# A change to a kernel

A Trainium2 kernel in raw Bass. Each change is traced through the code before it is run; then its result is given, and at the end why.

## The inputs

From the reference program:

~~~python
kernel_name = 'mk_perceiver_d2_seqx_r8_e2c65c'
~~~

The reference program's inputs, by name, type and shape:

~~~text
x: float32 [4, 128, 128]
ctx_1024: float32 [4, 2048, 128]
L0_xattn_Wq: float32 [128, 128]
L0_xattn_bq: float32 [128]
L0_xattn_Wk: float32 [128, 128]
L0_xattn_bk: float32 [128]
L0_xattn_Wv: float32 [128, 128]
L0_xattn_bv: float32 [128]
L0_xattn_Wo: float32 [128, 128]
L0_xattn_bo: float32 [128]
L0_attn_W_in: float32 [128, 512]
L0_attn_conv_w: float32 [256, 1, 4]
L0_attn_conv_b: float32 [256]
L0_attn_W_x: float32 [256, 40]
L0_attn_W_dt: float32 [8, 256]
L0_attn_b_dt: float32 [256]
L0_attn_A_log: float32 [256, 16]
L0_attn_D: float32 [256]
L0_attn_W_out: float32 [256, 128]
L0_ffn_w_gate: float32 [512, 128]
L0_ffn_w_up: float32 [512, 128]
L0_ffn_w_down: float32 [128, 512]
L1_xattn_Wg: float32 [128, 128]
L1_xattn_bg: float32 [128]
L1_xattn_Wo: float32 [128, 128]
L1_xattn_bo: float32 [128]
L1_attn_w_qkv: float32 [384, 128]
L1_attn_w_proj: float32 [128, 128]
L1_attn_b_proj: float32 [128]
L1_attn_rel_bias_table: float32 [32, 16]
L1_ffn_W1: float32 [512, 128]
L1_ffn_b1: float32 [512]
L1_ffn_W2: float32 [128, 512]
L1_ffn_b2: float32 [128]
~~~

## The kernel

This version passes the check below. Parts that the changes do not touch are left out, as marked.

~~~python
from contextlib import ExitStack
import concourse.bass as bass
from concourse import mybir
ALU = mybir.AluOpType
ACT = mybir.ActivationFunctionType
F32 = mybir.dt.float32
BF16 = mybir.dt.bfloat16
AX = mybir.AxisListType.X
P = 128
NB = 4
D = 128
T = NB * P
NH, HD = 16, 8
HG = 4
# ... lines 15 to 17 left out
DH = 2
NS = 16
DTR = 8
CONV = 4
INNER = 512
IC = INNER // P
# ... lines 24 to 31 left out
BC = 2 * NS
DBC = 3 * BC + DTR
EARLY = [("x", T), ("ident", P), ("wqT", D), ("wkT", D), ("wvT", D)]
COLS = [("bq", 1), ("bk", 1), ("bv", 1), ("head_mask", HG), ("conv_b", DH), ("b_dt", DH), ("d_skip", DH),
        ("a_log", DH * NS), ("b1", IC), ("bg", 1), ("one_hot", BC), ("woT", D), ("head_rows", D)]
LATE = [("w_in", 4 * P), ("w_x", DH * DBC), ("w_dt", DH * P), ("w_out", DH * D), ("w_gateT", INNER),
        ("w_upT", INNER), ("w_downT", INNER), ("w1T", INNER), ("w2T", INNER), ("wgT", D), ("wo1", D),
        ("wqkvT", 3 * D), ("w_projT", D), ("bias_table", NH), ("bias_hot", 2 * P)]
ROWS = ["bo0", "bo1", "b_proj", "b2"]
LAG = 2
RING = 5
INVERSE, INVERSE_T, VALUES, SCALE, PROJECT, ADD, RSTD, NORM, TURN = 6, 7, 8, 9, 10, 11, 11, 12, 13
def due(t, stage):
# ... lines 45 to 51 stand in the diff
FILLS = {"early_in": 20, "bc_parts": 16, "hidden": 12, "hidden_rest": 12, "swiglu_out": 4}
SSM_GROUPS = [(0, 2, [(1, 0), (1, 2 * P)], (0, 0)), (2, 3, [(2, 0), (2, P)], (2, 2 * P)),
              (3, 4, [(3, 0), (5, 0)], (4, 0))]
def places(fields):
    at, out = 0, {}
    for name, width in fields:
        out[name] = (at, at + width)
        at += width
    return out, at
def two_layers(nc, early, cols, late, rows, ctx_T, taps, ctx, out):
    st = ExitStack()
    with st:
        def sb(name, shape, dt=F32):
            return st.enter_context(nc.sbuf_tensor(name, shape, dt))
        def sem(name):
            return st.enter_context(nc.semaphore(name))
# ... lines 68 to 78 left out
        def L(name):
            return late_sb[:, la[name][0]:la[name][1]]
        def row(name):
            return rows_sb[:, ROWS.index(name), :]
        ident = E("ident")
# ... lines 84 to 87 left out
        bias_dram = nc.dram_tensor("bias_scratch", (NH, P * (REL + 2)), F32)
        X = [E("x").rearrange("p (b d) -> p b d", b=NB)]
        X += [sb(f"x{i}", [P, NB, D])[:, :, :] for i in range(1, 7)]
        xb = sb("xb", [P, NB, D])
# ... lines 92 to 96 left out
        xn_T = sb("xn_T", [P, T])
# ... lines 98 to 101 left out
        one_hot_b = sb("one_hot_b", [P, BC], BF16)
        v_T = sb("v_T", [P, P])
        k_T = sb("k_T", [P, T])
        v_heads = sb("v_heads", [P, NB, HG, NG, HG, HD])
        neg_max = sb("neg_max", [P, 4, HG])
        probs = sb("probs", [P, 4, HG, P])
# ... lines 108 to 114 left out
        def turn(branch, shape, dt=F32, at=None):
            size = 1
            for n in shape:
                size *= n
            words = size if dt == F32 else size // 2
            at = used.get(branch, 0) if at is None else at
            used[branch] = at + words
            assert used[branch] <= REGION, (branch, used[branch])
            flat = region[:, at:at + words]
            if dt != F32:
                flat = flat.bitcast(dt)
            if len(shape) == 1:
                return flat
            names = "abcdef"[:len(shape)]
            return flat.rearrange(f"p ({' '.join(names)}) -> p {' '.join(names)}", **dict(zip(names, shape)))
        decay = turn("ssm", [NDA, T])
        wz = turn("heads", [2, HG, NG, HG, HD], at=used["ssm"])
        u = turn("ssm", [DH, T])
        gate = turn("ssm", [DH, T])
        bc_parts = sb("bc_parts", [3 * BC, T], BF16)
        delta = turn("ssm", [DH, T])
        du = turn("ssm", [DH, T])
        a_neg = sb("a_neg", [P, DH, NS])
        loop_at = used["ssm"]
        w_tap = turn("ssm", [CONV, DH * P])
        xn_pad = turn("ssm", [NB, CONV - 1 + P])
        used["ssm"] = loop_at + 4 * T
        sp = turn("ssm", [DH, 3, T])
# ... lines 143 to 155 stand in the diff
        w_tmp = sb("w_tmp", [P, INNER])
        q_heads = turn("heads", [HG, T], at=8960)
        probs_T = turn("heads", [2 * NG, HG, P])
        w_names = ["w_gateT", "w_upT", "w_downT", "w1T", "w2T"]
        wq = [sb(f"wq_{n}", [P, INNER], BF16) for n in w_names]
        w_pair = sb("w_pair", [2, 1])
        w_diag = sb("w_diag", [2, 2])
        q_abs = sb("q_abs", [P, NB])
        q_step = sb("q_step", [P, NB])
        q_inv = sb("q_inv", [P, NB])
        q_mul = sb("q_mul", [P, NB])
        q_gate = sb("q_gate", [P, NB])
        q_up = sb("q_up", [P, NB])
        q_rnd = turn("swiglu", [NB, D])
        xq = sb("xq", [P, NB, D], BF16)
        xq_T = sb("xq_T", [P, T], BF16)
        sw = turn("swiglu", [NB, INNER])
        hid = turn("swiglu", [NB, INNER])
# ... lines 174 to 178 left out
        h_rnd = turn("swiglu", [NB, INNER])
        hq = turn("swiglu", [NB, INNER], BF16)
        hq_T = turn("swiglu", [NB, IC, P], BF16)
        neg_biased = turn("self", [3, HG, P])
# ... lines 183 to 190 left out
        p2 = turn("gated", [2, 4, 512])
        p2_T = turn("gated", [4, 4, P])
        mix_T = turn("gated", [2, P])
        g_T = turn("gated", [T])
        rel_bias = turn("gated", [NH, P])
        ext = sb("ext", [P, 2, 2, IC])
        ext_row = sb("ext_row", [2 * IC, 2])
        ident_255 = sb("ident_255", [2 * IC, 2 * IC])
        neg_round = sb("neg_round", [P, 1])
        rng = sb("rng", [P, 2, 2])
        zs = sb("zs", [P, 2, 8])
        t1 = turn("mlp", [T])
        t2 = turn("mlp", [T])
        h_T = turn("mlp", [IC, T])
        h_r1 = turn("mlp", [IC, T])
        h_r2 = turn("mlp", [IC, T])
# ... lines 207 to 217 stand in the diff
            return bank[b - 2][:, 0:P]
        def sums_bank(v):
            return bank[2 if v == 2 * NB - 1 else 7]
        def turned_xn(n, b):
            at = bank[[7 - b % 2 * 4, 6 if b else 7, 5 + b % 2, 7 if b == 3 else b][n]]
            return at[:, 3 * P:4 * P] if n == 1 else at[:, b * P:b * P + P]
        def turned_xq(b):
            return bank[0 if b % 2 else 7][:, 0:P // 2].bitcast(BF16)
        def kv_bank(v, i):
            return bank[4 if v == 0 and i == 1 else 6]
        def v_tok_at(v):
            return bank[6 if v else 4][:, 2 * P:3 * P]
        names = """taps_in early_in cols_in late_in rows_in bias_out bias_in stored consts ones_set eps_set act_step dve_step
# ... lines 231 to 237 stand in the diff
        S = {n: sem("s_" + n) for n in names}
# ... lines 239 to 244 stand in the diff
        @block.sync
        def _(sp_):
            sp_.dma_start(early_sb[:, :], early).then_inc(S["early_in"], 16)
            for half, here in ((slice(0, NC // 2), ctx_T_in[0]), (slice(NC // 2, NC), ctx_T_rest_in)):
                sp_.dma_start(ctx_T_sb[:, 0, half, :], ctx_T[0][:, half, :]).then_inc(here, 16)
            sp_.dma_start(cols_sb[:, :], cols).then_inc(S["cols_in"], 16)
            for b in range(1, NB):
                sp_.dma_start(ctx_T_sb[:, b, :, :], ctx_T[b]).then_inc(ctx_T_in[b], 16)
            sp_.dma_start(rows_sb[:, :, :].rearrange("p r d -> p (r d)"),
                          rows.partition_broadcast(P)).then_inc(S["rows_in"], 16)
            sp_.dma_start(late_sb[:, :], late).then_inc(S["late_in"], 16)
# ... lines 256 to 261 stand in the diff
            sp_.dma_start(skewed, bias_vec[:, None, 0:REL].to_broadcast([NH, P, REL])).then_inc(S["bias_out"], 16)
            sp_.wait_ge(S["bias_out"], 16)
            sp_.wait_ge(S["x_ready"], 3 * NB)
            by_query = bass.AP(bias_dram, P - 1, [[REL + 1, P], [P * (REL + 2), NH], [1, P]])
            sp_.dma_start(rel_bias[:, :, :], by_query).then_inc(S["bias_in"], 16)
            for b in (0, 2):
                sp_.wait_ge(S["x_ready"], 5 * NB + b + 1)
                sp_.dma_start(out[b], X[6][:, b, :]).then_inc(S["stored"], 16)
            sp_.wait_ge(S["stored"], 16 * NB)
        @block.gpsimd
        def _(pool):
# ... lines 273 to 279 left out
            done(pool.memset(v_heads[:, :, :, :, :, :].rearrange("p b j g k d -> p (b j g k d)"), 0.0), "pads")
            done(pool.memset(xn_pad[:, :, 0:CONV - 1], 0.0), "pads")
            done(pool.memset(decay[:, :, 0:T:P], 0.0), "pads")
            pool.wait_ge(S["early_in"], 16)
            for i, name in enumerate(("wkT", "wvT")):
# ... lines 285 to 287 left out
            def add_bias(i, name):
# ... lines 289 to 293 left out
                done(pool.tensor_tensor(xb[:, :, :], X[i], row(name)[:, None, :].to_broadcast([P, NB, D]), ALU.add),
# ... lines 295 to 298 left out
            for j in range(CONV):
                done(pool.tensor_tensor(w_tap[:, j, :], L("w_in")[:, 0:DH * P], w_tap[:, j, :], ALU.mult), "w_tap")
            pool.wait_ge(S["w_scaled"], 1)
            def quantise_weight(i):
# ... lines 303 to 305 left out
                link(pool.tensor_scalar(w_tmp[:, :], L(w_names[i]), w_inv[:, i:i + 1], ROUND, ALU.mult, ALU.add))
                link(pool.tensor_scalar(w_tmp[:, :], w_tmp[:, :], ROUND + top_q, ROUND - top_q, ALU.min, ALU.max))
                done(pool.tensor_scalar(wq[i][:, :], w_tmp[:, :], -ROUND, 1.0, ALU.add, ALU.mult), "w_quant")
            for i in range(3):
                quantise_weight(i)
            pool.wait_ge(S["dt_base"], 1)
            pool.wait_ge(S["sp_exp"], DH)
            done(pool.tensor_tensor(delta[:, 1, :], du[:, 1, :], sp[:, 1, 1, :], ALU.add), "delta_rest")
            pool.wait_ge(S["delta_rest"], 1)
            pool.wait_ge(S["u"], DH * len(SSM_GROUPS))
            done(pool.tensor_tensor(du[:, 1, :], delta[:, 1, :], u[:, 1, :], ALU.mult), "du_rest")
# ... lines 317 to 326 stand in the diff
            add_bias(4, "b_proj")
            add_bias(5, "b2")
        @block.scalar
        def _(act):
            steps = [0]
            def link(ins):
                done(ins, "act_step")
                steps[0] += 1
                act.wait_ge(S["act_step"], steps[0])
            def rsqrt_var(i, b):
                act.wait_ge(S["ln_mv"], NB * i + b + 1)
                link(act.activation(lnv[:, b:b + 1], mv[:, b, 1:2], ACT.Ln, bias=eps_col[:, :]))
                done(act.activation(rstd[:, b:b + 1], lnv[:, b:b + 1], ACT.Exp, scale=-0.5), "ln_rstd")
            def copy_xn_T(n, b):
                act.wait_ge(S["xnT"], NB * n + b + 1)
                dst = xn_pad[:, b, CONV - 1:] if n == 1 else xn_T[:, b * P:b * P + P]
                if n == 1:
                    act.wait_ge(S["pads"], 2)
                done(act.activation(dst, turned_xn(n, b), ACT.Copy), "xnT_sb")
            def keys(v):
                act.wait_ge(S["kv_ps"], 2 * v + 2 if v else 1)
                done(act.activation(k_T[:, v * P:v * P + P], bank[6][:, 0:P], ACT.Identity, bias=C("bk")), "k_sb")
# ... lines 349 to 367 left out
            def heads_out(v):
# ... lines 369 to 371 left out
                done(act.activation(o_T[:, :], bank[5][:, 0:P], ACT.Copy), "o_sb")
            def self_keys(b):
                act.wait_ge(S["kv_ps"], 2 * NB + 1 + b // (NB - 1))
                done(act.activation(k_T[:, b * P:b * P + P], bank[6][:, b * P:b * P + P], ACT.Copy), "k_sb")
            def attention(ph):
                for t in range(STEPS[ph]):
                    if ph == 0 and t % NG == 3 and t // NG + 1 < NB:
                        keys(t // NG + 1)
                    if t < 4 * NB:
# ... lines 381 to 388 left out
                        for j in range(HG):
                            h = HG * g + j
                            ins = act.activation(probs[:, w % 4, j, :], src[:, j, :], ACT.Exp,
                                                 bias=neg_max[:, w % 4, j:j + 1], scale=1.0 if ph == 0 else -1.0,
                                                 accum_out=row_sum[:, v % 2, h:h + 1])
                        done(ins, "probs")
# ... lines 395 to 406 left out
                    if ph == 1 and t in (1, 4, LAST_QK + 1):
                        self_keys((1, 4, LAST_QK + 1).index(t) + 1)
# ... lines 409 to 423 left out
            done(act.activation(one_hot_b[:, :], C("one_hot", 0, BC), ACT.Copy), "consts")
            done(act.activation(ident_b[:, :], ident, ACT.Copy), "consts")
            done(act.activation(ident_255[:, :], ident[0:2 * IC, 0:2 * IC], ACT.Copy, scale=INV255), "consts")
            a_rates = a_neg[:, :, :].rearrange("p a n -> p (a n)")
            link(act.activation(a_rates, C("a_log", 0, DH * NS), ACT.Exp))
            done(act.activation(a_rates, a_rates, ACT.Copy, scale=-1.0), "a_neg")
            attention(0)
            channel_inputs(0)
            channel_inputs(1)
            gates(0)
            gates(1)
            channel_inputs(2)
            gates(2)
            for hf in range(DH):
# ... lines 438 to 443 stand in the diff
                act.wait_ge(S["dt_ps"], hf + 1)
                done(act.activation(sp[:, hf, 0, :], bank[4 + hf][:, :], ACT.Abs, bias=C("b_dt", hf)), "sp_abs")
            for hf in range(DH):
# ... lines 447 to 477 stand in the diff
                    act.wait_ge(S["state"], k - NDA + 1)
                dst = decay[:, k % NDA, :].rearrange("p (b t) -> p b t", b=NB)[:, :, 1:]
# ... lines 480 to 493 stand in the diff
            for b in range(NB):
                act.wait_ge(S["q_mul"], b // 2 + 1)
                done(act.activation(q_rnd[:, b, :], xn[:, b, :], ACT.Identity, scale=q_mul[:, b:b + 1],
                                    bias=round_col[:, :]), "q_rnd")
            def copy_xq_T(b):
                act.wait_ge(S["xqT"], b + 1)
                done(act.activation(xq_T[:, b * P:b * P + P], turned_xq(b), ACT.Copy), "xqT_sb")
            def silu(b):
                act.wait_ge(S["q_gate"], 1)
                act.wait_ge(S["gate_ps"], b + 1)
                done(act.activation(sw[:, b, :], bank[1 + b % 2][:, :], ACT.Silu, scale=q_gate[:, b:b + 1]), "silu")
# ... lines 505 to 508 left out
            def copy_hq_T(b):
                act.wait_ge(S["hqT"], b + 1)
                done(act.activation(hq_T[:, b].rearrange("p c t -> p (c t)"),
                                    bank[5 + b % 2][:, 0:256].bitcast(BF16), ACT.Copy), "hqT_sb")
# ... lines 513 to 529 left out
            def copy_g(b):
                act.wait_ge(S["g_ps"], b + 1)
                done(act.activation(g_T[:, b * P:b * P + P], bank[4 + b % 2][:, b * P:b * P + P], ACT.Copy),
# ... lines 533 to 545 left out
            def copy_mix(b):
# ... lines 547 to 549 left out
                done(act.activation(mix_T[:, b % 2, :], bank[6][:, (b % 2) * P:(b % 2) * P + P], ACT.Copy), "mix_sb")
# ... lines 551 to 572 left out
            for b in (2, 3):
                act.wait_ge(S["xn"], 5 * NB + b + 1)
                done(act.activation(X[5][:, b, :], late_proj(b), ACT.Copy), "x_ready")
# ... lines 576 to 586 left out
            for b in (1, 3):
                act.wait_ge(S["x_ready"], 5 * NB + b + 1)
                act.dma_start(out[b], X[6][:, b, :]).then_inc(S["stored"], 16)
        @block.vector
        def _(dve):
# ... lines 592 to 602 left out
            def moments(i, b):
                if i:
                    dve.wait_ge(S["x_ready"], NB * (i - 1) + b + 1)
                link(dve.bn_stats(stats[:, b, :], X[i][:, b, :]))
                done(dve.bn_aggr(mv[:, b, :], stats[:, b, :]), "ln_mv")
            def normed(i, b):
                dve.wait_ge(S["ln_rstd"], NB * i + b + 1)
                done(dve.tensor_scalar(xn[:, b, :], X[i][:, b, :], mv[:, b, 0:1], rstd[:, b:b + 1],
                                       ALU.subtract, ALU.mult), "xn")
            def place_values(b, src):
                own = bass.AP(v_heads, b * HG * NG * HG * HD,
# ... lines 614 to 618 left out
            def reduce_weight(i):
                dve.wait_ge(S["late_in"], 16)
                done(dve.tensor_reduce(w_red[:, i:i + 1], L(w_names[i]), AX, ALU.add if i < 3 else ALU.max,
                                       apply_absolute_value=True), "w_red")
            def weight_sums():
# ... lines 624 to 626 left out
                link(dve.tensor_scalar(w_scale[:, 0:3], bank[6][:, 0:3], 1.0 / (INNER * D), 1e-5, ALU.mult, ALU.max))
                done(dve.tensor_scalar(w_diag[:, :], ident[0:2, 0:2], w_pair[:, 0:1], None, ALU.mult), "w_diag")
            def weight_inverses():
                dve.wait_ge(S["w_all"], 1)
                link(dve.tensor_scalar(w_scale[:, 3:5], bank[6][:, 8:10], INV127, 1e-8, ALU.mult, ALU.max))
                done(dve.reciprocal(w_inv[:, :], w_scale[:, :]), "w_scaled")
            def queries(ph, b):
# ... lines 634 to 636 left out
                q = bank[5][:, None, cols].to_broadcast([P, HG, P])
                mask = C("head_mask", 0, HG)[:, :, None].to_broadcast([P, HG, P])
                if ph == 0:
                    ins = dve.scalar_tensor_tensor(q_heads[:, :, cols], q, C("bq"), mask, ALU.add, ALU.mult)
                else:
                    ins = dve.tensor_tensor(q_heads[:, :, cols], q, mask, ALU.mult)
# ... lines 643 to 649 left out
            def scaled(v):
# ... lines 651 to 654 left out
                done(dve.tensor_tensor(attn_T[:, v % 2, :], o_T[:, :], sums_bank(v)[:, P:2 * P], ALU.mult), "attn")
            def inverse(v):
                dve.wait_ge(S["probs"], 4 * v + 4)
# ... lines 658 to 669 left out
            def attention(ph):
                i_out = 1 if ph == 0 else 5
                for t in range(STEPS[ph]):
                    if t < 4 * NB:
                        w = ph * 16 + t
                        b, g = t // NG, t % NG
                        if ph == 0 and t == 3:
                            dve.wait_ge(S["pads"], 1)
# ... lines 678 to 680 left out
                        if ph == 0:
                            if w >= 4:
                                dve.wait_ge(S["probs"], w - 3)
                            done(dve.tensor_reduce(neg_max[:, w % 4, :], src, AX, ALU.max, negate=True), "neg_max")
                        else:
                            dve.wait_ge(S["bias_in"], 16)
                            dve.wait_ge(S["probs"], w - 2)
# ... lines 688 to 693 left out
                    if t in query_steps:
                        queries(ph, query_steps.index(t) + 1)
# ... lines 696 to 704 left out
                    if due(t, ADD) is not None:
# ... lines 706 to 709 left out
                        done(dve.tensor_tensor(X[i_out][:, b, :], bank[5][:, 2 * P:3 * P], xb[:, b, :], ALU.add),
# ... lines 711 to 739 left out
            def affine_bounds(i, w):
                z = zs[:, i, :]
                at = mark(dve.tensor_scalar(z[:, 7:8], rng[:, i, 1:2], z[:, 1:2], 255.0, ALU.mult, ALU.mult))
                done(dve.tensor_tensor(z[:, 5:6], z[:, 0:1], w_scale[:, w:w + 1], ALU.mult), "z_out")
                after(at)
                link(dve.tensor_scalar(z[:, 2:3], z[:, 7:8], ROUND, ROUND, ALU.add, ALU.max))
                link(dve.tensor_scalar(z[:, 6:7], z[:, 2:3], ROUND + 255.0, -1.0, ALU.min, ALU.mult))
                mark(dve.tensor_scalar(z[:, 3:4], z[:, 6:7], 2.0 * ROUND, None, ALU.add))
                link(dve.tensor_scalar(z[:, 4:5], z[:, 6:7], 2.0 * ROUND, 255.0, ALU.add, ALU.add))
            done(dve.memset(eps_col[:, :], EPS), "eps_set")
            link(dve.memset(round_col[:, :], ROUND))
            link(dve.memset(neg_round[:, :], -ROUND))
            dve.wait_ge(S["early_in"], 16)
            moments(0, 0)
            moments(0, 1)
            normed(0, 0)
            moments(0, 2)
            normed(0, 1)
            moments(0, 3)
            queries(0, 0)
# ... lines 760 to 765 stand in the diff
                done(dve.tensor_copy(bc_parts[0:end, :], bc_rest[0:end, :]), "bc_parts")
                dve.wait_ge(S["bc_parts"], 1 if end > BC else 2)
            for hf in range(DH):
                dve.wait_ge(S["sp_abs"], hf + 1)
                ins = dve.tensor_scalar(du[:, hf, :], bank[4 + hf][:, :], C("b_dt", hf), 0.0, ALU.add, ALU.max)
            done(ins, "dt_base")
            dve.wait_ge(S["dt_base"], 1)
            dve.wait_ge(S["sp_exp"], 1)
            done(dve.tensor_tensor(delta[:, 0, :], du[:, 0, :], sp[:, 0, 1, :], ALU.add), "delta")
            dve.wait_ge(S["delta"], 1)
            dve.wait_ge(S["u"], DH * (len(SSM_GROUPS) - 1) + 1)
# ... lines 777 to 787 stand in the diff
            for k in range(NS * DH):
                if k == 1:
                    drive(2)
                    dve.wait_ge(S["du_rest"], 1)
                    drive(1)
                if k >= 2 and k + 1 < NS * DH and (k + 1) // DH not in BY_PE:
                    drive(k + 1)
                if k // DH in BY_PE:
                    dve.wait_ge(S["drive_pe"], DH * BY_PE.index(k // DH) + k % DH + 1)
                else:
                    dve.wait_ge(S["drive"], 3 if k == 1 else drives_before(k) + 1)
                dve.wait_ge(S["decay"], k + 1)
                if k >= 3:
                    dve.wait_ge(S["read"], k - 2)
                done(dve.tensor_tensor_scan(state[:, k % 3, :], decay[:, k % NDA, :], bank[3 + k % 3][:, :], 0.0,
# ... lines 803 to 811 stand in the diff
                dve.wait_ge(S["y"], DH * (NS - 1) + hf + 1)
                done(dve.tensor_tensor(y2[:, hf, :], bank[6 + hf][:, :], gate[:, hf, :], ALU.mult), "y2")
            for b in range(NB):
                dve.wait_ge(S["out_ps"], b + 1)
                done(dve.tensor_tensor(X[2][:, b, :], bank[b][:, 0:P], X[1][:, b, :], ALU.add), "x_ready")
                moments(2, b)
            def token_steps(src, size, step, inv, mul, pair, ready, between=()):
                cols = slice(2 * pair, 2 * pair + 2)
                between = list(between) + [None] * 3
                at = mark(dve.tensor_reduce(size[:, cols], src[:, cols, :], AX, ALU.max, apply_absolute_value=True))
                if between[0]:
# ... lines 823 to 832 left out
                done(dve.tensor_scalar(mul[:, cols], inv[:, cols], 127.0, None, ALU.mult), ready)
# ... lines 834 to 841 left out
            done(dve.tensor_scalar(q_gate[:, :], q_step[:, :], w_scale[:, 0:1], INV127, ALU.mult, ALU.mult), "q_gate")
            link(dve.tensor_scalar(q_up[:, :], q_step[:, :], w_scale[:, 1:2], INV127, ALU.mult, ALU.mult))
# ... lines 844 to 846 left out
            def hidden(b):
                dve.wait_ge(S["silu"], b + 1)
                dve.wait_ge(S["up_ps"], b + 1)
                done(dve.scalar_tensor_tensor(hid[:, b, :], bank[3 + b % 2][:, :], q_up[:, b:b + 1], sw[:, b, :],
                                              ALU.mult, ALU.mult), "hid")
# ... lines 852 to 861 left out
            link(dve.tensor_scalar(h_out[:, :], h_step[:, :], w_scale[:, 2:3], INV127, ALU.mult, ALU.mult))
            rounded(2)
            rounded(3)
            for b in range(NB):
                dve.wait_ge(S["down"], b + 1)
                done(dve.scalar_tensor_tensor(X[3][:, b, :], bank[7 if b % 2 else 0][:, 0:D], h_out[:, b:b + 1],
                                              X[2][:, b, :], ALU.mult, ALU.add), "x_ready")
# ... lines 869 to 880 left out
            def finish_gated(b):
# ... lines 882 to 886 left out
                done(dve.scalar_tensor_tensor(X[4][:, b, :], bank[7][:, 128 + (b % 2) * P:256 + (b % 2) * P],
                                              inv[:, b:b + 1], xb[:, b, :], ALU.mult, ALU.add), "x_ready")
# ... lines 889 to 919 left out
            def late_normed(b):
                dve.wait_ge(S["ln_rstd"], 5 * NB + b + 1)
                done(dve.tensor_scalar(xn[:, b, :], late_proj(b), mv[:, b, 0:1], rstd[:, b:b + 1],
                                       ALU.subtract, ALU.mult), "xn")
# ... lines 924 to 940 left out
            rounded_at = mark(dve.tensor_scalar(t1, bank[6][:, :], zs[:, 0, 1:2], ROUND, ALU.mult, ALU.add))
# ... lines 942 to 952 left out
            last = IC - 1
            rounded_at = mark(dve.tensor_scalar(h_r1[:, last, :], h_T[:, last, :], zs[:, 1, 1:2], ROUND,
                                                ALU.mult, ALU.add))
            affine_bounds(1, 4)
            def clip(c):
                if c == last:
# ... lines 959 to 962 left out
                return done(ins, "h_clip") if c == last else mark(ins)
# ... lines 964 to 966 left out
            clip(last)
# ... lines 968 to 974 left out
            for b in range(NB):
                dve.wait_ge(S["down8"], b + 1)
                done(dve.scalar_tensor_tensor(X[6][:, b, :], bank[3 + b][:, 0:D], zs[:, 1, 5:6], xb[:, b, :],
                                              ALU.mult, ALU.add), "x_ready")
        @block.tensor
        def _(pe):
            def mm(dst, lhsT, rhs, start=True, stop=True):
                return pe.matmul(dst, lhsT, rhs, start=start, stop=stop)
            def turn_xn(i, n, b):
# ... lines 984 to 986 left out
                elif n == 1:
# ... lines 988 to 992 left out
                elif b >= 2:
# ... lines 994 to 996 left out
                done(pe.transpose(turned_xn(n, b), xn[:, b, :], ident), "xnT")
            def keep_warm(n, at):
                for _ in range(n):
                    mm(bank[at][:, 0:2 * P], ones[:, :].bitcast(BF16)[:, 0:P], ones[:, :].bitcast(BF16))
            def keys_values(v, i):
                if v >= 2:
                    pe.wait_ge(S["v_sb"], v)
                elif v == 1:
                    pe.wait_ge(S["k_sb"], 1)
                for j in range(HG):
                    pe.wait_ge(ctx_T_rest_in if v == 0 and j >= HG // 2 else ctx_T_in[v], 16)
                    for g in range(NG):
                        ins = mm(kv_bank(v, i)[32 * g:32 * g + 32, i * P:i * P + P],
# ... lines 1010 to 1012 left out
            def turn_values(v):
                pe.wait_ge(S["k_sb"], v + 1)
                pe.wait_ge(S["vT_sb"], v + 1)
                done(pe.transpose(v_tok_at(v), v_T[:, :], ident), "v_tok_ps")
            def weight_sums():
# ... lines 1018 to 1021 left out
                mm(bank[6][:, 0:3], ones[:, :], w_red[:, 0:3])
                pe.transpose(bank[6][0:2, P:2 * P], w_red[:, 3:5], ident)
                done(mm(bank[6][0:NH, 2 * P:4 * P], L("bias_table")[0:NBUCKET, :], L("bias_hot")[0:NBUCKET, :]), "bias_vec")
            def spread_maxima():
                pe.wait_ge(S["w_diag"], 1)
                done(mm(bank[6][:, 8:10], ones[0:2, :], w_diag[:, :]), "w_all")
            def channels(i, part):
# ... lines 1029 to 1031 left out
                if part == "gates":
                    for hf in range(DH):
                        ins = mm(bank[gate_bank][:, at + hf * n:at + hf * n + n],
                                 L("w_in")[:, (DH + hf) * P:(DH + hf + 1) * P], xn_pad[:, b0:b1, CONV - 1:])
# ... lines 1036 to 1039 left out
                for j in range(CONV):
                    ins = mm(bank[conv_bank][:, col:col + n], w_tap[:, j, part * P:part * P + P],
                             xn_pad[:, b0:b1, j:j + P], j == 0, j == CONV - 1)
                done(ins, "conv_ps")
            def self_queries_keys(b0, b1):
# ... lines 1045 to 1049 left out
                done(mm(bank[5][:, cols], L("wqkvT")[:, 0:D], xn_T[:, cols]), "q_ps")
                done(mm(bank[6][:, cols], L("wqkvT")[:, D:2 * D], xn_T[:, cols]), "kv_ps")
            def self_values():
                pe.wait_ge(S["xnT_sb"], 4 * NB)
                for b in range(NB):
                    ins = mm(bank[7][:, b * P:b * P + P], xn_T[:, b * P:b * P + P], L("wqkvT")[:, 2 * D:3 * D])
                done(ins, "v_ps")
            def turn_probs(w):
                pe.wait_ge(S["probs"], w + 1)
                for j in range(HG):
                    ins = pe.transpose(step_bank(w)[:, j * P:j * P + P], probs[:, w % 4, j, :], ident)
                done(ins, "probs_T_ps")
            def turn_inverse(ph, b):
# ... lines 1063 to 1067 left out
                elif b >= 1:
                    pe.wait_ge(S["attn"], v)
                elif ph == 1:
# ... lines 1071 to 1073 left out
                done(pe.transpose(sums_bank(v)[0:NH, 0:P], inv_sum[:, v % 2, :], ident), "invT_ps")
            def heads(ph, b):
# ... lines 1076 to 1081 left out
                elif b >= 1:
                    pe.wait_ge(S["x_ready"], (0 if ph == 0 else 4 * NB) + b)
                for j in range(HG):
                    for g in range(NG):
                        ins = mm(bank[5][32 * g:32 * g + 32, 0:P],
# ... lines 1087 to 1089 left out
            def spread_inverse(ph, b):
                v = ph * NB + b
                pe.wait_ge(S["invT_sb"], v + 1)
                done(mm(sums_bank(v)[:, P:2 * P], C("head_rows", 0, D)[0:NH, :], inv_T[:, :]), "spread_ps")
            def scores(ph, t):
# ... lines 1095 to 1102 left out
                for j in range(HG):
                    for i in range(2):
                        rows = slice(32 * (g0 + i), 32 * (g0 + i) + 32)
                        ins = mm(step_bank(t + i)[:, j * P:j * P + P], q_heads[rows, j, cols], k_T[rows, cols])
                        if j == HG - 1:
                            done(ins, "scores")
            def attention(ph):
                w_o = C("woT", 0, D) if ph == 0 else L("w_projT")
                for t in range(STEPS[ph]):
# ... lines 1112 to 1118 left out
                    if ph == 0 and t == 1:
                        pe.wait_ge(S["xnT_sb"], NB)
                        done(mm(bank[5][:, P:T], E("wqT"), xn_T[:, P:T]), "q_ps")
# ... lines 1122 to 1145 left out
                    if due(t, PROJECT) is not None:
                        v = ph * NB + due(t, PROJECT)
                        pe.wait_ge(S["attn"], v + 1)
                        done(mm(bank[5][:, 2 * P:3 * P], attn_T[:, v % 2, :], w_o), "proj")
# ... lines 1150 to 1160 left out
            done(mm(bank[5][:, 0:P], E("wqT"), xn_T[:, 0:P]), "q_ps")
# ... lines 1162 to 1165 left out
            for i, (b0, b1, _, _) in enumerate(SSM_GROUPS):
                cols = slice(b0 * P, b1 * P)
                for hf in range(DH):
                    pe.wait_ge(S["u"], DH * i + hf + 1)
                    ins = mm(bank[6][0:DBC, cols], L("w_x")[:, hf * DBC:(hf + 1) * DBC], u[:, hf, cols],
                             hf == 0, hf == DH - 1)
            done(ins, "dbc_ps")
            pe.wait_ge(S["dt_sb"], 1)
            for hf in range(DH):
                done(mm(bank[4 + hf][:, :], L("w_dt")[96:96 + DTR, hf * P:hf * P + P], dt_low[96:96 + DTR, :]), "dt_ps")
            keep_warm(FILLS["bc_parts"], 7)
# ... lines 1177 to 1208 stand in the diff
            def drive(k):
                n, hf = k // DH, k % DH
# ... lines 1211 to 1236 stand in the diff
                    pe.wait_ge(S["read_last"], 1)
                else:
                    pe.wait_ge(S["read"], k + 1)
                done(mm(bank[6 + hf][:, :], ident, read[:, k % 3, :], False, n == NS - 1), "y")
            for hf in range(DH):
                pe.wait_ge(S["y2"], hf + 1)
                for b in range(NB):
                    ins = mm(bank[b][:, 0:P], y2[:, hf, b * P:b * P + P],
                             L("w_out")[:, hf * D:hf * D + D], hf == 0, hf == DH - 1)
                    if hf == DH - 1:
                        done(ins, "out_ps")
# ... lines 1248 to 1252 left out
            def gate_up(b):
# ... lines 1254 to 1257 left out
                done(mm(bank[1 + b % 2][:, :], xq_T[:, b * P:b * P + P], wq[0][:, :]), "gate_ps")
                if b >= 2:
                    pe.wait_ge(S["hid"], b - 1)
                done(mm(bank[3 + b % 2][:, :], xq_T[:, b * P:b * P + P], wq[1][:, :]), "up_ps")
# ... lines 1262 to 1269 left out
            def down(b):
# ... lines 1271 to 1274 left out
                for c in range(IC):
                    ins = mm(bank[7 if b % 2 else 0][:, 0:D], hq_T[:, b, c, :], wq[2][:, c * P:c * P + P],
# ... lines 1277 to 1297 left out
            def gated_queries(b):
# ... lines 1299 to 1301 left out
                done(mm(bank[4 + b % 2][:, b * P:b * P + P], L("wgT"), xn_T[:, b * P:b * P + P]), "g_ps")
            def gated_scores(b, g):
                if b >= 1:
                    pe.wait_ge(S["p2"], 4 * (b - 1) + g + 1)
                done(mm(bank[g][:, :], g_T[:, b * P:b * P + P],
                        ctx_T_sb[:, b, 4 * g:4 * g + 4, :].rearrange("p c k -> p (c k)")), "g_scores")
            def mix(b, g):
# ... lines 1309 to 1313 left out
                for c in range(4):
                    ins = mm(bank[6][:, (b % 2) * P:(b % 2) * P + P], ctx_sb[:, b, HG * c + g, :], p2_T[:, w % 4, c, :],
                             g == 0 and c == 0, g == 3 and c == 3)
                done(ins, "mix")
            def project_mix(b):
# ... lines 1319 to 1323 left out
                done(mm(bank[7][:, 128 + (b % 2) * P:256 + (b % 2) * P], mix_T[:, b % 2, :], L("wo1")), "fin")
# ... lines 1325 to 1334 left out
            for b in range(NB):
                ins = mm(bank[7][:, b:b + 1], xn_T[:, b * P:b * P + P], C("bg"))
# ... lines 1337 to 1340 left out
            for b in range(NB):
                for g in range(4):
# ... lines 1343 to 1346 left out
                    for c in range(4):
                        ins = pe.transpose(bank[4 + w % 2][:, c * P:c * P + P], p2[:, b % 2, g, c * P:c * P + P], ident)
# ... lines 1349 to 1362 left out
            def late_project(b):
# ... lines 1364 to 1366 left out
                mm(late_proj(b), ident, xb[:, b, :], True, False)
                pe.wait_ge(S["attn"], v + 1)
                done(mm(late_proj(b), attn_T[:, v % 2, :], L("w_projT"), False, True), "proj")
            def turn_last_xn(b):
                pe.wait_ge(S["xn"], 5 * NB + b + 1)
                ins = pe.transpose(bank[6][:, b * P:b * P + P], xn[:, b, :], ident)
                if b == NB - 1:
                    done(ins, "xnT_all")
            def extremes(i):
                pe.wait_ge(S["ext"], NB + i)
                done(pe.transpose(bank[7][0:2 * IC, 384:512], ext[:, i, :, :].rearrange("p m c -> p (m c)"), ident),
                     "ext_ps")
                pe.wait_ge(S["ext_row"], i + 1)
                done(mm(bank[7][:, 256:256 + 2 * IC], ext_row[:, i:i + 1].to_broadcast([2 * IC, P]), ident_255[:, :]),
# ... lines 1381 to 1397 left out
            for c in range(IC):
                done(mm(bank[c][:, :], wq[3][:, c * P:c * P + P], xq_T[:, :]), "hid_ps")
            extremes(1)
            for i, c in enumerate((0, 1, IC - 1, 2)):
# ... lines 1402 to 1405 left out
                for b in range(NB):
                    ins = mm(bank[3 + b][:, 0:D], h_q[:, c, b * P:b * P + P], wq[4][:, c * P:c * P + P],
# ... lines 1408 to 1422 left out
def packed(inputs):
# ... lines 1424 to 1431 left out
    def col(v):
        return v.reshape(-1, P).T
    head_mask = np.zeros((P, HG), np.float32)
    one_hot = np.zeros((P, BC), np.float32)
    for p in range(P):
        head_mask[p, p // HD % HG] = HD ** -0.5
        if p < 3 * BC:
            one_hot[p, p % BC] = 1.0
# ... lines 1440 to 1442 left out
    w_x = a["L0_attn_W_x"]
    w_x = np.concatenate([w_x[:, DTR:]] * 3 + [w_x[:, :DTR]], 1)
    early = {"x": a["x"].transpose(1, 0, 2).reshape(P, T), "ident": np.eye(P, dtype=np.float32),
             "wqT": a["L0_xattn_Wq"].T, "wkT": a["L0_xattn_Wk"].T, "wvT": a["L0_xattn_Wv"].T}
    cols = {"bq": col(a["L0_xattn_bq"]), "bk": col(a["L0_xattn_bk"]), "bv": col(a["L0_xattn_bv"]), "head_mask": head_mask,
# ... lines 1448 to 1450 left out
            "woT": a["L0_xattn_Wo"].T, "head_rows": head_rows}
    late = {"w_in": a["L0_attn_W_in"], "w_x": by_chunk(w_x), "w_dt": rows_of(a["L0_attn_W_dt"], 96),
            "w_out": by_chunk(a["L0_attn_W_out"]), "w_gateT": a["L0_ffn_w_gate"].T, "w_upT": a["L0_ffn_w_up"].T,
            "w_downT": by_chunk(a["L0_ffn_w_down"].T), "w1T": a["L1_ffn_W1"].T, "w2T": by_chunk(a["L1_ffn_W2"].T),
            "wgT": a["L1_xattn_Wg"].T, "wo1": a["L1_xattn_Wo"], "wqkvT": a["L1_attn_w_qkv"].T,
            "w_projT": a["L1_attn_w_proj"].T, "bias_table": rows_of(a["L1_attn_rel_bias_table"]), "bias_hot": buckets()}
    rows = [a[n] for n in ("L0_xattn_bo", "L1_xattn_bo", "L1_attn_b_proj", "L1_ffn_b2")]
    context = a["ctx_1024"]
    return {
# ... lines 1460 to 1464 left out
        "taps": np.ascontiguousarray(a["L0_attn_conv_w"].reshape(DH * P, CONV).T.reshape(-1)),
        "ctx": np.ascontiguousarray(context),
    }
def kernel(**inputs):
# ... lines 1469 to 1472 left out
    args = [nc.dram_tensor(n, a.shape, mybir.dt.from_np(a.dtype), kind="ExternalInput").ap() for n, a in arrays.items()]
    out = nc.dram_tensor("out", (NB, P, D), F32, kind="ExternalOutput").ap()
# ... lines 1475 to 1477 left out
~~~

## The check

Each version is built for the chip and then run in the instruction-level simulator with its race detector on. The run must end, and the outputs must be finite and agree with the reference within bounds. A version can fail by a data race, a semaphore race, a deadlock, NaN or inf, wrong values, a read of memory that it has not written, or a refusal by the build. The simulator fills memory that was never written with NaN and refuses most reads of bytes that still belong to an earlier tile.

## Change 1, to the kernel above

~~~diff
--- before.py
+++ after.py
@@ -45,7 +45,9 @@
     b = (t - stage) // NG
     return b if (t - stage) % NG == 0 and 0 <= b < NB else None
 STEPS = NG * (NB - 1) + TURN + 1, 4 * NB
-BY_PE = tuple(range(5, NS, 2))
+BY_PE = (4, 5, 7, 8, 9, 11, 12, 13, 15)
+BY_B = tuple(n for n in range(NS) if n not in BY_PE)
+C_GROUPS = [(0, 1), (1, 2), (2, 5), (5, 8), (8, 12), (12, NS)]
 WEIGHTS = 9
 LAST_TURN, LAST_QK = 2, 6
 CHANNELS = {17: [(0, 0)], 18: [(0, 1)], 23: [(0, "gates"), (1, "gates")], 25: [(1, 0), (1, 1)]}
@@ -143,13 +145,16 @@
         bc_rest = turn("ssm", [T])
         dt_low = turn("ssm", [T])
         state = turn("ssm", [3, T], at=loop_at)
-        c_sb = turn("ssm", [2, T])
         read = turn("ssm", [3, T])
         skip = turn("skip", [DH, P], at=loop_at + 12 * T)
         y2 = turn("ssm", [DH, T])
         du_T = turn("ssm", [NB, DH, P])
-        du_B = turn("ssm", [NB, DH, P])
+        du_B = turn("ssm", [2, NB, DH, P])
+        c_region = turn("ssm", [3, T])
         b_tok = sb("b_tok", [P, NB, NS])
+        bc_f32 = sb("bc_f32", [BC, T])
+        c_own = sb("c_own", [P, 2, T])
+        c_dram = nc.dram_tensor("c_scratch", (NS, T), F32)
         w_red = sb("w_red", [P, 5])
         w_scale = sb("w_scale", [P, 5])
         w_inv = sb("w_inv", [P, 5])
@@ -207,11 +212,24 @@
         h_q = turn("mlp", [IC, T], BF16)
         bank = [st.enter_context(nc.psum_tensor(f"bank{i}", [P, 512], F32)) for i in range(8)]
         def spread_bank(n):
-            return 1 if n == 1 else 0
+            return BY_B.index(n) % 2 * 2
+        def c_rows(n):
+            if n < 2:
+                return c_own[:, n, :]
+            if n < 5:
+                return c_region[:, n - 2, :]
+            if n < 8:
+                return (xn_T[:, :], k_T[:, :], xb[:, :, :].rearrange("p b d -> p (b d)"))[n - 5]
+            if n < 12:
+                return probs[:, n - 8].rearrange("p h k -> p (h k)")
+            return X[n - 9].rearrange("p b d -> p (b d)")
+        def c_full(n):
+            n0, n1 = C_GROUPS[c_group(n)]
+            return 16 * (n1 - n0)
+        def c_group(n):
+            return next(i for i, (n0, n1) in enumerate(C_GROUPS) if n0 <= n < n1)
         def drives_before(k):
             return k - DH * sum(n < k // DH for n in BY_PE)
-        def spreads_before(n):
-            return n - sum(m < n for m in BY_PE)
         def step_bank(w):
             return bank[w % (4 * NB) % RING]
         def late_proj(b):
@@ -231,7 +249,7 @@
             pool_step w_red w_diag w_all w_scaled w_quant bias_vec bias_sb ln_mv ln_rstd xn xnT xnT_sb x_ready
             xb_ready q_ps q_heads wz kv_ps k_sb vT_sb v_tok_ps v_ps v_sb scores neg_max probs probs_T_ps
             probs_T_sb pv inv_sum invT_ps invT_sb spread_ps o_sb attn proj gates_ps conv_ps w_tap u gate_sb dbc_ps
-            bc_hi bc_parts dt_sb dt_ps sp_abs sp_exp dt_base delta delta_rest du du_rest read_last skip a_neg pads b_ps c_ps c_sb
+            bc_hi bc_parts dt_sb dt_ps sp_abs sp_exp dt_base delta delta_rest du du_rest read_last skip a_neg pads b_ps bc_f32 c_out
             decay drive drive_pe b_tok_ps b_tok duT duT_sb du_B state read y y2 out_ps q_mul q_rnd h_mul h_rnd xq q_gate xqT xqT_sb gate_ps up_ps silu
             hid hq hqT hqT_sb down g_ps g_sb g_scores c_gate_ps c_gate row_max shift p2 p2T p2T_sb mix mix_sb
             fin ext ext_ps ext_row rng z_inv z_out xnT_all xq8 hid_ps hid_sb h_round h_clip h_q h_q_last down8""".split()
@@ -239,6 +257,7 @@
         ctx_T_in = [sem(f"s_ctx_T_in{b}") for b in range(NB)]
         ctx_T_rest_in = sem("s_ctx_T_rest_in")
         ctx_in = [sem(f"s_ctx_in{b}") for b in range(NB)]
+        c_in = [sem(f"s_c_in{i}") for i in range(len(C_GROUPS))]
         def done(ins, name):
             return ins.then_inc(S[name], 1)
         block = st.enter_context(nc.Block())
@@ -256,6 +275,11 @@
             sp_.dma_start(w_tap[:, :, :].rearrange("p j c -> p (j c)"), taps.partition_broadcast(P)).then_inc(S["taps_in"], 16)
             for b in range(NB):
                 sp_.dma_start(ctx_sb[:, b, :, :], ctx[b].rearrange("(p r) d -> p r d", r=NC)).then_inc(ctx_in[b], 16)
+            sp_.wait_ge(S["bc_f32"], 1)
+            sp_.dma_start(c_dram.ap(), bc_f32[NS:BC, :]).then_inc(S["c_out"], 16)
+            sp_.wait_ge(S["c_out"], 16)
+            for n in range(NS):
+                sp_.dma_start(c_rows(n), bass.AP(c_dram, n * T, [[0, P], [1, T]])).then_inc(c_in[c_group(n)], 16)
             sp_.wait_ge(S["bias_sb"], 1)
             sp_.wait_ge(S["state"], 2)
             skewed = bass.AP(bias_dram, 0, [[P * (REL + 2), NH], [REL + 2, P], [1, REL]])
@@ -317,10 +341,10 @@
             for k in range(NS * DH - 1):
                 n = k // DH
                 pool.wait_ge(S["state"], k + 1)
-                pool.wait_ge(S["c_sb"], n + 1)
+                pool.wait_ge(c_in[c_group(n)], c_full(n))
                 if k >= 3:
                     pool.wait_ge(S["y"], k - 2)
-                done(pool.tensor_tensor(read[:, k % 3, :], state[:, k % 3, :], c_sb[:, n % 2, :], ALU.mult), "read")
+                done(pool.tensor_tensor(read[:, k % 3, :], state[:, k % 3, :], c_rows(n), ALU.mult), "read")
             for i in (3, 4):
                 quantise_weight(i)
             add_bias(3, "bo1")
@@ -438,6 +462,7 @@
                 done(act.activation(skip[:, hf, :], ident, ACT.Copy, scale=C("d_skip", hf)), "skip")
             act.wait_ge(S["dbc_ps"], 1)
             done(act.activation(dt_low[96:96 + DTR, :], bank[6][96:96 + DTR, :], ACT.Copy), "dt_sb")
+            act.wait_ge(S["bc_f32"], 1)
             done(act.activation(bc_parts[:, :], bank[6][0:3 * BC, :], ACT.Copy), "bc_hi")
             act.preload_act_table_set("natural_log_exp_and_others")
             for hf in range(DH):
@@ -447,31 +472,24 @@
                 act.wait_ge(S["sp_abs"], hf + 1)
                 link(act.activation(sp[:, hf, 2, :], sp[:, hf, 0, :], ACT.Exp, scale=-1.0))
                 done(act.activation(sp[:, hf, 1, :], sp[:, hf, 2, :], ACT.Ln, bias=1.0), "sp_exp")
-            def copy_c(n):
-                act.wait_ge(S["c_ps"], n + 1)
-                if n >= 2:
-                    act.wait_ge(S["read"], DH * (n - 1))
-                done(act.activation(c_sb[:, n % 2, :], bank[2][:, :], ACT.Copy), "c_sb")
             def copy_du_T(hf):
                 act.wait_ge(S["duT"], hf + 1)
                 done(act.activation(du_T[:, :, hf, :], bank[1][:, :].rearrange("p (b c) -> p b c", b=NB), ACT.Copy),
                      "duT_sb")
             def scale_du(n):
                 i = BY_PE.index(n)
-                if i:
-                    act.wait_ge(S["drive_pe"], DH * i)
-                else:
+                if i >= 2:
+                    act.wait_ge(S["drive_pe"], DH * (i - 1))
+                elif i == 0:
                     act.wait_ge(S["b_tok"], 1)
                     act.wait_ge(S["duT_sb"], DH)
                 for b in range(NB):
-                    ins = act.activation(du_B[:, b].rearrange("p h c -> p (h c)"), du_T[:, b].rearrange("p h c -> p (h c)"),
+                    ins = act.activation(du_B[:, i % 2, b].rearrange("p h c -> p (h c)"), du_T[:, b].rearrange("p h c -> p (h c)"),
                                          ACT.Copy, scale=b_tok[:, b, n:n + 1])
                 done(ins, "du_B")
             act.wait_ge(S["a_neg"], 1)
             for k in range(NS * DH):
                 n, hf = k // DH, k % DH
-                if hf == 0 and n:
-                    copy_c(n)
                 if n == 0:
                     act.wait_ge(S["delta_rest" if hf else "delta"], 1)
                 if k >= NDA:
@@ -480,14 +498,13 @@
                 src = delta[:, hf, :].rearrange("p (b t) -> p b t", b=NB)[:, :, 1:]
                 done(act.activation(dst, src, ACT.Exp, scale=a_neg[:, hf, n:n + 1]), "decay")
                 if k == 0:
-                    copy_c(0)
                     act.wait_ge(S["b_tok_ps"], 1)
-                    done(act.activation(b_tok[:, :, :].rearrange("p b n -> p (b n)"), bank[5][:, 0:NB * NS], ACT.Copy),
-                         "b_tok")
-                if k in (5, 6):
-                    copy_du_T(k - 5)
-                if hf == DH - 1 and n + 1 in BY_PE:
-                    scale_du(n + 1)
+                    done(act.activation(b_tok[:, :, :], bank[1][:, 0:P].rearrange("p (b n) -> p b n", b=NB)[:, :, 0:NS],
+                                        ACT.Copy), "b_tok")
+                if k in (2, 4):
+                    copy_du_T(k // 2 - 1)
+                if hf == DH - 1 and n + 2 in BY_PE:
+                    scale_du(n + 2)
             for b in range(NB):
                 rsqrt_var(2, b)
             act.preload_act_table_set("silu_and_others")
@@ -760,6 +777,8 @@
             normed(0, 2)
             normed(0, 3)
             attention(0)
+            dve.wait_ge(S["dbc_ps"], 1)
+            done(dve.tensor_copy(bc_f32[:, :], bank[6][0:BC, :]), "bc_f32")
             dve.wait_ge(S["bc_hi"], 1)
             for rest, end in ((bank[6], 2 * BC), (bc_rest, BC)):
                 link(dve.tensor_tensor(bc_rest[0:end, :], rest[0:end, :], bc_parts[0:end, :], ALU.subtract))
@@ -777,11 +796,9 @@
             done(dve.tensor_tensor(du[:, 0, :], delta[:, 0, :], u[:, 0, :], ALU.mult), "du")
             def drive(k):
                 n, hf = k // DH, k % DH
-                dve.wait_ge(S["b_ps"], spreads_before(n) + 1)
+                dve.wait_ge(S["b_ps"], BY_B.index(n) + 1)
                 if k >= 3:
                     dve.wait_ge(S["state"], k - 2)
-                if k == 2:
-                    dve.wait_ge(S["b_tok"], 1)
                 done(dve.tensor_tensor(bank[3 + k % 3][:, :], du[:, hf, :], bank[spread_bank(n)][:, :], ALU.mult), "drive")
             dve.wait_ge(S["du"], 1)
             drive(0)
@@ -803,9 +820,9 @@
                                             ALU.mult, ALU.add), "state")
             last = NS * DH - 1
             dve.wait_ge(S["state"], last + 1)
-            dve.wait_ge(S["c_sb"], NS)
+            dve.wait_ge(c_in[c_group(NS - 1)], c_full(NS - 1))
             dve.wait_ge(S["y"], last - 2)
-            done(dve.tensor_tensor(read[:, last % 3, :], state[:, last % 3, :], c_sb[:, (NS - 1) % 2, :], ALU.mult),
+            done(dve.tensor_tensor(read[:, last % 3, :], state[:, last % 3, :], c_rows(NS - 1), ALU.mult),
                  "read_last")
             dve.wait_ge(S["gate_sb"], len(SSM_GROUPS))
             for hf in range(DH):
@@ -1177,32 +1194,25 @@
             pe.wait_ge(S["bc_parts"], 2)
             pe.wait_ge(S["consts"], 2)
             def spread_b(n):
-                if n == 2:
-                    pe.wait_ge(S["drive"], DH + 1)
-                elif n > 2:
-                    pe.wait_ge(S["drive"], drives_before(DH * n))
+                i = BY_B.index(n)
+                if i >= 2:
+                    pe.wait_ge(S["drive"], DH * (i - 1) + (i == 2))
                 else:
                     pe.wait_ge(S["gate_sb"], len(SSM_GROUPS))
-                if n not in BY_PE:
-                    done(mm(bank[spread_bank(n)][:, :], one_hot_b[0:3 * BC, n:n + 1].to_broadcast([3 * BC, P]),
-                            bc_parts[:, :]), "b_ps")
-            def spread_c(n):
-                if n >= 1:
-                    pe.wait_ge(S["c_sb"], n)
-                done(mm(bank[2][:, :], one_hot_b[0:3 * BC, NS + n:NS + n + 1].to_broadcast([3 * BC, P]),
-                        bc_parts[:, :]), "c_ps")
+                done(mm(bank[spread_bank(n)][:, :], one_hot_b[0:3 * BC, n:n + 1].to_broadcast([3 * BC, P]),
+                        bc_parts[:, :]), "b_ps")
             def tokens_of_b():
-                pe.wait_ge(S["dt_base"], 1)
+                pe.wait_ge(S["bc_f32"], 1)
                 for b in range(NB):
-                    for hf in range(DH):
-                        ins = mm(bank[5][:, b * NS:b * NS + NS], u[:, hf, b * P:b * P + P],
-                                 L("w_x")[:, hf * DBC:hf * DBC + NS], hf == 0, hf == DH - 1)
+                    ins = pe.transpose(bank[1][:, b * BC:b * BC + BC], bc_f32[:, b * P:b * P + P], ident[0:BC, 0:BC])
                 done(ins, "b_tok_ps")
             def turn_du(hf):
                 if hf:
                     pe.wait_ge(S["duT_sb"], hf)
+                    pe.wait_ge(S["du_rest"], 1)
                 else:
-                    pe.wait_ge(S["drive"], 2 * DH)
+                    pe.wait_ge(S["du"], 1)
+                    pe.wait_ge(S["b_tok"], 1)
                 for b in range(NB):
                     ins = pe.transpose(bank[1][:, b * P:b * P + P], du[:, hf, b * P:b * P + P], ident)
                 done(ins, "duT")
@@ -1211,26 +1221,20 @@
                 pe.wait_ge(S["du_B"], BY_PE.index(n) + 1)
                 pe.wait_ge(S["state"], k - 2)
                 for b in range(NB):
-                    ins = pe.transpose(bank[3 + k % 3][:, b * P:b * P + P], du_B[:, b, hf, :], ident)
+                    ins = pe.transpose(bank[3 + k % 3][:, b * P:b * P + P], du_B[:, BY_PE.index(n) % 2, b, hf, :], ident)
                 done(ins, "drive_pe")
             spread_b(0)
-            spread_c(0)
             spread_b(1)
             tokens_of_b()
-            spread_c(1)
             pe.wait_ge(S["skip"], DH)
             for hf in range(DH):
                 mm(bank[6 + hf][:, :], skip[:, hf, :], u[:, hf, :], True, False)
             for k in range(NS * DH):
                 n, hf = k // DH, k % DH
-                if k in (2, 4):
-                    turn_du(k // 2 - 1)
-                if hf == 0 and n + 2 < NS and n != 1:
+                if k in (1, 2):
+                    turn_du(k - 1)
+                if hf == 0 and n + 2 in BY_B:
                     spread_b(n + 2)
-                    spread_c(n + 2)
-                elif k == 3:
-                    spread_b(3)
-                    spread_c(3)
                 if (k + 3) // DH in BY_PE:
                     drive(k + 3)
                 if k == NS * DH - 1:
~~~

### Trace

1. Diff inventory.
- BY_PE becomes nine states; BY_B=(0,1,2,3,6,10,14); C_GROUPS is new.
- Region: `c_sb` goes, `read` moves, `du_B` doubles, `c_region` [3,T] is new. `bc_f32`, `c_own`, `c_dram` are new.
- `spread_bank` alternates banks 0 and 2. `c_rows` reuses xn_T, k_T, xb, probs and X[3..6].
- Semaphores: c_ps and c_sb go; bc_f32, c_out and c_in[6] come.
- SP stores C rows and broadcasts them back; Pool and the last DVE read use `c_rows`.
- ACT: wait on bc_f32, copy_c removed, scale_du double-buffered, b_tok read from bank 1, copy_du_T at k=2 and 4.
- DVE: bc_f32 copy, new b_ps count, b_tok wait removed.
- PE: new spread_b waits, tokens_of_b by transpose, turn_du at k=1 and 2, spread_c removed.

2. Region layout in units of T from loop_at. Early: w_tap 0-2, xn_pad 2 to 3T+12 words, sp 4-10, bc_rest 10-11, dt_low 11-12, skip at 12 (256 words). Loop: state 0-3, read 3-6, y2 6-8, du_T 8-10, du_B 10-14, c_region 14-17.

3. Is `read` laid over live sp? Slot 1 covers sp[0,0] and slot 2 covers sp[0,1]. sp[0,0] is read by ACT before sp_exp; sp[0,1] is read by DVE for delta. Pool writes these only after `S["state"]` 2 and 3, which follow decays that wait on delta. Closed.

4. Does du_T hit sp[1,1], which Pool reads for delta_rest? copy_du_T(0) runs at ACT k=2, after k=1 passed `"delta_rest" if hf`. Ordered.

5. du_B slot 0 (10-12) covers bc_rest and dt_low, last read before bc_parts 2 and dt_ps. Slot 1 (12-14) covers skip. scale_du(5), i=1, has no wait of its own, but ACT already passed `act.wait_ge(S["duT"], hf + 1)`. Those transposes follow the skip matmuls on PE, and matmuls complete in program order. The overlay is safe.

6. c_region size: REGION and NDA are in omitted lines. The heads branch already needs 8960+2048+4096=15104 words if NG=4. With NDA=4 (an assumption), the new end is (12+17)*512=14848, which fits. The overlap would be probs_T, whose PE reads finish through proj before DVE leaves attention(0). The SBUF growth is 2 KiB for bc_f32 and 4 KiB for c_own, plus any allocator rounding; the total cannot be formed.

7. C destinations. SP waits `S["bc_f32"]`, incremented by DVE after attention(0). The xn_T reads end in q_ps; channel inputs use xn_pad. The k_T reads end in scores, the probs reads in probs_T_ps, and the xb read is DVE's own ADD. All precede DVE's end of attention. X[3..6] are written only later. Next writers: add_bias(3) overwrites xb (n=7) after the Pool loop, whose `S["y"]` waits cover reads 14 and 15. X[3] and xn_T are rewritten after out_ps, downstream of y. X[6] (n=15) is read last by DVE, behind c_in.

8. c_in counts: groups hold 1,1,3,3,4,4 DMAs, full at 16,16,48,48,64,64. Waits ask only for the full count, so partial completions cannot satisfy one; the Trainium skill's DMA page warns of exactly the partial case. The DRAM store is waited for at c_out 16 before the loads.

9. bc_f32 contents: w_x packs [B,C] three times, then dt. Bank 6 rows 0:32 are therefore B then C, and rows 16:32 give C[n] at DRAM offset n*T. The transposes give [128,32] at columns b*32; b_tok takes 0:16 of each. The values are right.

10. Bank 6: can the DVE copy of 0:32 overlap ACT's dt_low read of 96:104? Yes, both follow dbc_ps. The Trainium skill's PSUM page gives conflict per bank and 32-partition quadrant, with different quadrants clean; these are quadrants 0 and 3. The overlapping ACT read of 0:96 is behind the new `act.wait_ge(S["bc_f32"], 1)`, and DVE's later reads are behind bc_hi.

11. Banks 0 and 2. DVE's drive order is 0,2,1,3,4,... spread_b(2) (i=2, bank 0) waits for 3, so drives 0 and 1 are finished. i=3 waits 4 (drives 2,3). i=4, n=6 waits 6 (k=4,5). i=5, n=10 waits 8. i=6, n=14 waits 10 (k=12,13). Each equals the last reader of that bank. i<2 waits gate_sb.

12. Bank 1: tokens_of_b follows gate_sb on PE; turn_du(0) waits b_tok, turn_du(1) waits duT_sb 1 and du_rest. The DVE b_tok wait protected bank 5, which no longer holds the tokens; bank 5's earlier dt readers are behind sp_abs and dt_base.

13. Start-up liveness. PE k=0 waits drive 3. DVE has b_ps 2 and needs du_rest, state 1 and decays, none needing PE's loop, so it gets there. PE k=1 needs b_tok from ACT k=0. PE k=2 needs duT_sb 1 from ACT k=2, then drive 4 from DVE k=2, which needs state 1. PE k=5 runs drive(8): du_B 1 from ACT k=5 (duT_sb 2 at k=4) and state 6. State 6 needs read 3, which needs no y. No cycle.

14. Middle: scale_du(7) at ACT k=11 waits drive_pe 2, i.e. n=4 released slot 0. scale_du(9) at k=15 waits 6: PE drives 14,15 at k=11,12 need state 13, and decays up to 15 are already issued. DVE k=12 waits drive 12-4+1=9; eight drives precede it, with b_ps 5 from PE k=8.

15. Last: scale_du(15) at k=27 waits 14, n=12's drives 24,25 at PE k=21,22, needing state 23. drive(31) at PE k=28 waits state 29 and du_B 9. DVE waits drive_pe 2*8+2=18, the total. The counts close.

16. Added waits: ACT waits bc_f32, DVE waits dbc_ps, and PE reaches dbc_ps from u, before that ACT wait. SP's later bias_sb wait follows independently. No loop.

17. Weighing: nothing printed fails. The riskiest new access is the DMA overlay onto attention buffers, closed by `sp_.wait_ge(S["bc_f32"], 1)` after DVE's attention(0). What remains is the unseen region and SBUF sizes, and the concurrent quadrant reads of bank 6. The forecast is a pass.

Verdict before the run: it passes the check (chance of passing: 79 in 100).

### Result

The version passed the check. It also gave the right result on a Trainium2 chip.

## Why change 1 passed

A near version failed with a data race:

~~~text
PsumBankConflict: PSUM bank conflict (core 0): Activation READ(bank6) and the earlier DVE READ(bank6) both use PSUM bank 6, partitions 0-31, and nothing orders them: the earlier instruction is DVE instruction #95 and engine Activation is only synchronized with DVE instructions through #94.
Prior Instruction I-1166 : DVE TensorCopy wait:S[s_dbc_ps]>=1 out=[dt.float32@bc_f32_set:[[512, 32], [1, 512]]] in=[dt.float32@bank6_set:[[512, 32], [1, 512]]]  update:S[s_bc_f32]++1
Current Instruction I-496 : ACT Activation out=[dt.bfloat16@bc_parts_set:[[512, 96], [1, 512]]] in=[dt.float32@bank6_set:[[512, 96], [1, 512]], 0, 1, 0] func=ActivationFunctionType.Copy  update:S[s_bc_hi]++1
~~~

From that version to this one:

~~~diff
--- before.py
+++ after.py
@@ -463,4 +463,5 @@
             act.wait_ge(S["dbc_ps"], 1)
             done(act.activation(dt_low[96:96 + DTR, :], bank[6][96:96 + DTR, :], ACT.Copy), "dt_sb")
+            act.wait_ge(S["bc_f32"], 1)
             done(act.activation(bc_parts[:, :], bank[6][0:3 * BC, :], ACT.Copy), "bc_hi")
             act.preload_act_table_set("natural_log_exp_and_others")
@@ -1196,5 +1197,5 @@
                 i = BY_B.index(n)
                 if i >= 2:
-                    pe.wait_ge(S["drive"], DH * (i - 1))
+                    pe.wait_ge(S["drive"], DH * (i - 1) + (i == 2))
                 else:
                     pe.wait_ge(S["gate_sb"], len(SSM_GROUPS))
~~~

The riskiest place is PSUM bank 6 once `dbc_ps` has been raised. The change adds a reader there: DVE's `dve.tensor_copy(bc_f32[:, :], bank[6][0:BC, :])`, on partitions 0-31. ACT copies `bank[6][0:3 * BC, :]`, partitions 0-95, into `bc_parts`. Both engines wait for `dbc_ps`, but that orders each only after PE and not against the other.

In the near version nothing more stood between them. The message names that pair: the ACT read of bank 6 and the earlier DVE TensorCopy, partitions 0-31, nothing ordering them. In this version `act.wait_ge(S["bc_f32"], 1)` stands before ACT's wide copy, and the DVE copy itself increments `bc_f32`, so ACT starts after that read has completed. The other line that differs, in `spread_b`, has no part in this conflict: at a count of 2 only drives 0 and 2 are finished, and the third makes PE also wait for drive 1's read of bank 0, as step 11 counts.

DVE's next bank 6 reads come after `dve.wait_ge(S["bc_hi"], 1)`. In the kernel before the change that wait was enough, because DVE made no earlier read of these results.

The `dt_low` copy may still overlap the DVE copy. It reads partitions 96-103, another quadrant.

The deciding rule comes from the message and from the Trainium skill's PSUM page: two engines may not access one bank and 32-partition quadrant at the same time, reads against reads included. The page counts this as a hardware error with wrong data. The near version on a chip: not run.

The trace in hindsight. The forecast was right. Step 10 decided it: it found the overlapping reads of bank 6 and closed them with the new `bc_f32` wait, the pair that the near version's message names. The recount agrees on the region end of 14848 words under its assumption, the full `c_in` counts 16, 16, 48, 48, 64 and 64, the ninth drive awaited at k=12, and the final `drive_pe` count of 18. Step 6 rested on left-out values of REGION and NDA; the accepted build settles that the buffers fit. The overlap of the `dt_low` read with the DVE copy passed the checker, and the chip gave the right result.

To carry over. When a change adds a second engine's read of a PSUM bank, check that a semaphore orders it against every other engine's access to the same bank and 32-partition quadrant, reads included; a shared wait on the producer does not.
